# A change to a kernel

A Trainium2 kernel in Tile. Each change is traced through the code before it is run; then its result is given, and at the end why.

## The inputs

From the reference program:

~~~python
kernel_name = 'mk_prb_d1_jaxref_r4_7dc0e7'
~~~

The reference program's inputs, by name, type and shape:

~~~text
L0_attn_inputs_q: float32 [1, 4096, 256]
L0_attn_wq: float32 [256, 256]
L0_attn_bq: float32 [256]
L0_attn_aq: float32 [1]
L0_attn_wk: float32 [256, 256]
L0_attn_bk: float32 [256]
L0_attn_ak: float32 [1]
L0_attn_wv: float32 [256, 256]
L0_attn_bv: float32 [256]
L0_attn_av: float32 [1]
L0_attn_wo: float32 [256, 256]
L0_attn_bo: float32 [256]
L0_ffn_wqkv: float32 [2, 256, 1536]
L0_ffn_q_scale: float32 [2, 64]
L0_ffn_k_scale: float32 [2, 64]
L0_ffn_wo: float32 [2, 512, 256]
L0_ffn_ln_g: float32 [2, 256]
L0_ffn_ln_b: float32 [2, 256]
L0_ffn_w1: float32 [2, 256, 1364]
L0_ffn_b1: float32 [2, 1364]
L0_ffn_w2: float32 [2, 682, 256]
L0_ffn_b2: float32 [2, 256]
~~~

## The kernel

This version passes the check below. Parts that the changes do not touch are left out, as marked.

~~~python
import math
from contextlib import ExitStack
import numpy as np
import concourse.bass as bass
import concourse.tile as tile
from concourse import mybir
from concourse.masks import make_identity
from concourse._compat import with_exitstack
F32 = mybir.dt.float32
BF = mybir.dt.bfloat16
I32 = mybir.dt.int32
AF = mybir.ActivationFunctionType
ALU = mybir.AluOpType
AX = mybir.AxisListType
PSUM = bass.MemoryType.PSUM
DRAM = bass.MemoryType.DRAM
S, D, H, DH = 4096, 256, 16, 16
NT = S // 128
NG = S // 512
EPS = 1e-5
FH, FD, WIN, INNER, HID = 8, 64, 128, 512, 682
DEPTH = 2
GT = 256
NGF = S // GT
BIG = -1.0e30
QPARTS = (0, 0, 1, 1, 0, 2, 1, 2)
KPARTS = (0, 1, 0, 1, 2, 0, 2, 1)
LNC = float(np.log(np.sqrt(np.float32(D)) / np.log(np.float32(1 + D))))
EXPLN = "natural_log_exp_and_others"
LAG = 4
R_BUFS = 6
U_BUFS = 2
PRO_LIVE = 6
FFN_SHARE = 1.03
FFN_PRIO = -130
GELU_PRIO = 100
MAX_PRIO = 200
@with_exitstack
def tile_yat_attention_and_local_ffn(ctx: ExitStack, tc: tile.TileContext, io, out):
    nc = tc.nc
    (x, wq, bq, aq, wk, bk, ak, wv, bv, av, wo, bo, wqkv, q_scale, k_scale, fwo, ln_g, ln_b,
     w1, b1, w2, b2, tables, cpack, lmask, spread) = io
    V, A, G, T = nc.vector, nc.scalar, nc.gpsimd, nc.tensor
    cp = ctx.enter_context(tc.tile_pool(name="const", bufs=1))
    dp = ctx.enter_context(tc.tile_pool(name="dram", bufs=1, space=DRAM))
    ps_s = ctx.enter_context(tc.tile_pool(name="ps_s", bufs=3, space=PSUM))
    ps_v = ctx.enter_context(tc.tile_pool(name="ps_v", bufs=1, space=PSUM))
    ps_f = ctx.enter_context(tc.tile_pool(name="ps_f", bufs=1, space=PSUM))
    hq = ctx.enter_context(tc.tile_pool(name="hq", bufs=2))
    A.preload_act_table_set(EXPLN)
    vh = [hq.tile([128, NT, 17], F32, name=f"vh{i}", bufs=1) for i in range(2)]
    for v_ in vh:
        G.memset(v_[:, :, 16:17], 1.0)
    neg1 = cp.tile([3, 128], BF, name="neg1")
    G.memset(neg1, -1.0)
    pav = ps_v.tile([128, 512], F32, name="pv")
    V.memset(pav, 0.0)
    ident = cp.tile([128, 128], F32, name="ident")
    make_identity(nc, ident)
    consts = cp.tile([128, 32 + 17], F32, name="consts")
    nc.sync.dma_start(consts, cpack)
    blk16 = consts[:, 0:32].rearrange("p (c h) -> p c h", c=2)
    sred = consts[:, 32:49]
    one1 = cp.tile([128, 1], F32, name="one1")
    G.memset(one1, 1.0)
    floor = cp.tile([128, 1], F32, name="floor")
    G.memset(floor, 1.0e-9)
    tiny = cp.tile([128, 1], F32, name="tiny")
    G.memset(tiny, 1.0e-37)
    nhalf = cp.tile([128, NT, H], F32, name="nhalf")
    cneg = cp.tile([128, NT, H], F32, name="cneg")
    q_d = [[dp.tile([3, 128, S], BF, name=f"{m}_d{c}") for c in range(2)] for m in "qk"]
    v_d = dp.tile([S, D], F32, name="v_d")
    xres_d = [[dp.tile([GT, D], F32, name=f"xres{l}_{g}") for g in range(NGF)] for l in range(2)]
    xT_d = [[dp.tile([D, GT], F32, name=f"xT{l}_{g}") for g in range(NGF)] for l in range(2)]
    ff_d = [dp.tile([GT, D], F32, name=f"ff_{g}") for g in range(NGF)]
    o_d = [dp.tile([H, 16, 512], F32, name=f"o_{g}") for g in range(NG)]
    den_d = [dp.tile([H, 512], F32, name=f"den_{g}") for g in range(NG)]
    rec_d = [dp.tile([H, 512], F32, name=f"rec_{g}") for g in range(NG)]
    loaded = {}
    def load_k(h):
        c, r = h // 8, 16 * (h % 8)
        t = hq.tile([128, S], BF, name="K")
        for i, p in enumerate(KPARTS):
            nc.sync.dma_start(t[16 * i:16 * i + 16, :], q_d[1][c][p, r:r + 16, :])
        loaded[h] = t
    def load_v(h):
        nc.sync.dma_start(vh[h % 2][:, :, 0:16], v_d[:, h * 16:h * 16 + 16].rearrange("(t p) d -> p t d", p=128))
    def load_q(h, qb):
        c, r = h // 8, 16 * (h % 8)
        t = hq.tile([128, 512], BF, name="Q")
        for i, p in enumerate(QPARTS):
            nc.sync.dma_start(t[16 * i:16 * i + 16, :], q_d[0][c][p, r:r + 16, qb * 512:(qb + 1) * 512])
        loaded[h, qb] = t
    def exp_exact(t, pool):
        z, n_, p_ = (pool.tile([128, 3], F32, name=f"ex{i}") for i in range(3))
        e_ = pool.tile([128, 3], I32, name="exi")
        V.tensor_scalar(z, t, LNC, None, ALU.mult)
        V.tensor_scalar(n_, z, 1.0 / math.log(2.0), 12582912.0, ALU.mult, ALU.add)
        V.tensor_scalar(n_, n_, 12582912.0, None, ALU.subtract)
        V.scalar_tensor_tensor(z, n_, -0.693359375, z, ALU.mult, ALU.add)
        V.scalar_tensor_tensor(z, n_, 2.12194440e-4, z, ALU.mult, ALU.add)
        V.tensor_scalar(p_, z, 1.0 / 40320, 1.0 / 5040, ALU.mult, ALU.add)
        for d in (720, 120, 24, 6, 2, 1, 1):
            V.tensor_tensor(p_, p_, z, ALU.mult)
            V.tensor_scalar(p_, p_, 1.0 / d, None, ALU.add)
        V.tensor_scalar(e_, n_, 8388608.0, 1065353216.0, ALU.mult, ALU.add)
        V.tensor_tensor(t, p_, e_.bitcast(F32), ALU.mult)
    with tc.tile_pool(name="pro", bufs=1) as pp, tc.tile_pool(name="pro2", bufs=2) as p2, \
            tc.tile_pool(name="pro3", bufs=PRO_LIVE) as p3:
        X = pp.tile([128, NT, D], F32, name="X")
        xv = x.rearrange("o (t p) c -> p (o t) c", p=128)
        for i in range(NG):
            nc.sync.dma_start(X[:, 4 * i:4 * i + 4], xv[:, 4 * i:4 * i + 4])
        W, bs, sc, nsc, wn = {}, {}, {}, {}, {}
        scs = pp.tile([128, 3], F32, name="scs")
        nscs = pp.tile([128, 3], F32, name="nscs")
        for nm, w, a in (("k", wk, ak), ("q", wq, aq), ("v", wv, av)):
            W[nm] = pp.tile([128, 2, D], F32, name=f"w{nm}")
            nc.scalar.dma_start(W[nm], w.rearrange("(k p) n -> p k n", p=128))
            sc[nm] = scs[:, "kqv".index(nm):"kqv".index(nm) + 1]
            nc.scalar.dma_start(sc[nm], a.rearrange("(o n) -> o n", o=1).broadcast_to([128, 1]))
        for nm, b in (("k", bk), ("q", bq)):
            bs[nm] = pp.tile([128, 2], F32, name=f"b{nm}")
            nc.scalar.dma_start(bs[nm], b.rearrange("(c p) -> p c", p=128))
        bs["v"] = pp.tile([128, D], F32, name="bv")
        nc.scalar.dma_start(bs["v"], bv.rearrange("(o n) -> o n", o=1).broadcast_to([128, D]))
        ones = pp.tile([128, 128], F32, name="ones")
        G.memset(ones, 1.0)
        st = pp.tile([128, NT, 6], F32, name="st")
        mv = pp.tile([128, NT, 2], F32, name="mv")
        ve = pp.tile([128, NT], F32, name="ve")
        rs = pp.tile([128, NT], F32, name="rs")
        tm = pp.tile([128, NT], F32, name="tm")
        xsq = pp.tile([128, NT], F32, name="xsq")
        ns = {}
        XT = pp.tile([128, 2, S], F32, name="XT")
        XSQ = pp.tile([128, S], F32, name="XSQ")
        normed = set()
        def norm(g):
            ts = slice(4 * g, 4 * g + 4)
            for t in range(4 * g, 4 * g + 4):
                V.bn_stats(st[:, t, :], X[:, t, :])
                V.bn_aggr(mv[:, t, :], st[:, t, :])
            V.tensor_scalar(ve[:, ts], mv[:, ts, 1], EPS, None, ALU.add)
            A.activation(rs[:, ts], ve[:, ts], AF.Ln)
            A.activation(rs[:, ts], rs[:, ts], AF.Exp, scale=-0.5)
            yield
            V.tensor_tensor(tm[:, ts], rs[:, ts], rs[:, ts], ALU.mult)
            V.tensor_tensor(tm[:, ts], tm[:, ts], ve[:, ts], ALU.mult)
            V.tensor_scalar(tm[:, ts], tm[:, ts], -0.5, 1.5, ALU.mult, ALU.add)
            V.tensor_tensor(rs[:, ts], rs[:, ts], tm[:, ts], ALU.mult)
            V.tensor_tensor(tm[:, ts], rs[:, ts], rs[:, ts], ALU.mult)
            V.scalar_tensor_tensor(xsq[:, ts], mv[:, ts, 1], float(D), tm[:, ts], ALU.mult, ALU.mult)
            V.tensor_scalar(xsq[:, ts], xsq[:, ts], EPS, None, ALU.add)
            for t in range(4 * g, 4 * g + 4):
                V.tensor_scalar(X[:, t, :], X[:, t, :], mv[:, t, 0:1], rs[:, t:t + 1], ALU.subtract, ALU.mult)
            pt = ps_s.tile([128, 2, 512], F32, name="pt")
            for t in range(4):
                for c in range(2):
                    T.transpose(pt[:, c, t * 128:(t + 1) * 128], X[:, 4 * g + t, c * 128:(c + 1) * 128], ident)
            yield
            gs = slice(g * 512, (g + 1) * 512)
            A.copy(XT[:, :, gs], pt)
            for z in range(2):
                f = 2 * g + z
# ... lines 167 to 169 left out
            pt = ps_s.tile([128, 512], F32, name="pt")
            for t in range(4):
                T.matmul(pt[:, t * 128:(t + 1) * 128], lhsT=xsq[:, 4 * g + t:4 * g + t + 1].broadcast_to([128, 128]),
                         rhs=ident, start=True, stop=True)
            A.copy(XSQ[:, gs], pt)
            normed.add(g)
        def neg_recip(t):
            e = p3.tile([128, 2, 512], F32, name="e", bufs=3)
            A.activation(e, t, AF.Ln, bias=floor)
            A.activation(e, e, AF.Exp, scale=-1.0)
            yield
            V.tensor_tensor(t, t, e, ALU.mult)
            V.scalar_tensor_tensor(t, t, 2.0, e, ALU.subtract, ALU.mult)
        def yat_qk(nm, g):
            m = "qk".index(nm)
            gs = slice(g * 512, (g + 1) * 512)
            ps = ps_s.tile([128, 2, 512], F32, name="pt")
            for c in range(2):
                for k in range(2):
                    T.matmul(ps[:, c], lhsT=W[nm][:, k, c * 128:(c + 1) * 128], rhs=XT[:, k, gs],
                             start=k == 0, stop=k == 1)
            yield
            y = p3.tile([128, 2, 512], F32, name="y")
            A.activation(y, ps, AF.Square)
            t = p3.tile([128, 2, 512], F32, name="yt")
            V.scalar_tensor_tensor(t, ps, -2.0, XSQ[:, gs].unsqueeze(1).broadcast_to([128, 2, 512]), ALU.mult, ALU.add)
            yield
            for c in range(2):
                A.activation(t[:, c], t[:, c], AF.Relu, bias=wn[nm][:, c:c + 1])
            yield from neg_recip(t)
            V.tensor_tensor(y, y, t, ALU.mult)
            yield
            for c in range(2):
                A.activation(y[:, c], y[:, c], AF.Identity, bias=bs[nm][:, c:c + 1], scale=nsc[nm])
            pb = p2.tile([128, 2, 3, 512], BF, name="pb")
            V.tensor_copy(pb[:, :, 0], y)
            V.tensor_tensor(t, y, pb[:, :, 0], ALU.subtract)
            yield
            A.copy(pb[:, :, 1], t)
            V.tensor_tensor(pb[:, :, 2], t, pb[:, :, 1], ALU.subtract)
            for c in range(2):
                nc.sync.dma_start(q_d[m][c].rearrange("s p n -> p s n")[:, :, gs], pb[:, c])
            A.activation(y, y, AF.Square)
            yield
            pn = ps_f.tile([H, 512], F32, name="pf")
            for c in range(2):
                T.matmul(pn, lhsT=blk16[:, c], rhs=y[:, c], start=c == 0, stop=c == 1)
            yield
            if nm == "k":
                ns[g] = p2.tile([H, 512], F32, name="ns", bufs=3)
                A.copy(ns[g], pn)
                if g == NG - 1:
                    load_q(0, 0)
                    load_k(0)
                return
            V.tensor_tensor(ns[g], ns[g], pn, ALU.add)
            yield
            pn = ps_f.tile([128, 4, H], F32, name="pf")
            for j in range(4):
                T.transpose(pn[:, j], ns[g][:, j * 128:(j + 1) * 128], ident[0:H, 0:H])
            yield
            V.tensor_scalar(nhalf[:, 4 * g:4 * g + 4], pn, 0.5, None, ALU.mult)
            V.tensor_scalar(cneg[:, 4 * g:4 * g + 4], pn, EPS, -0.25, ALU.add, ALU.mult)
        def yat_v(g):
            ps = ps_s.tile([128, 4, D], F32, name="pt")
            for j in range(4):
                for k in range(2):
                    T.matmul(ps[:, j], lhsT=XT[:, k, (4 * g + j) * 128:(4 * g + j + 1) * 128], rhs=W["v"][:, k],
                             start=k == 0, stop=k == 1)
            yield
            y = p3.tile([128, 4, D], F32, name="y")
            A.activation(y, ps, AF.Square)
            t = p3.tile([128, 4, D], F32, name="yt")
            V.scalar_tensor_tensor(t, ps, -2.0, wn["v"].unsqueeze(1).broadcast_to([128, 4, D]), ALU.mult, ALU.add)
            yield
            for j in range(4):
                A.activation(t[:, j], t[:, j], AF.Relu, bias=xsq[:, 4 * g + j:4 * g + j + 1])
            yield from neg_recip(t.rearrange("p t d -> p (t d)").rearrange("p (a b) -> p a b", a=2))
            V.tensor_tensor(y, y, t, ALU.mult)
            V.scalar_tensor_tensor(y, y, nsc["v"], bs["v"].unsqueeze(1).broadcast_to([128, 4, D]), ALU.mult, ALU.add)
            nc.sync.dma_start(v_d[g * 512:(g + 1) * 512, :].rearrange("(t p) d -> p t d", p=128), y)
        first = norm(0)
        next(first)
        next(first)
        for nm in "kqv":
            sqw = p2.tile([128, 2, D], F32, name="sqw")
            A.activation(sqw, W[nm], AF.Square)
            pt = ps_s.tile([128, D], F32, name="pt")
            if nm == "v":
                wn[nm] = pp.tile([128, D], F32, name="wnv")
                for k in range(2):
                    T.matmul(pt, lhsT=ones, rhs=sqw[:, k], start=k == 0, stop=k == 1)
                A.copy(wn[nm], pt)
            else:
                wn[nm] = pp.tile([128, 2], F32, name=f"wn{nm}")
                for c in range(2):
                    for k in range(2):
                        T.matmul(pt[:, c:c + 1], lhsT=sqw[:, k, c * 128:(c + 1) * 128], rhs=ones[:, 0:1],
                                 start=k == 0, stop=k == 1)
                V.tensor_copy(wn[nm], pt[:, 0:2])
        exp_exact(scs, pp)
        V.tensor_scalar(nscs, scs, -1.0, None, ALU.mult)
        for i, nm in enumerate("kqv"):
            V.tensor_scalar(bs[nm], bs[nm], sc[nm], None, ALU.mult)
            nsc[nm] = nscs[:, i:i + 1]
        todo = [(None, first), (None, norm(1))]
        todo += [(0, yat_qk("k", 0))]
        for g in range(NG):
            if g + 2 < NG:
                todo.append((None, norm(g + 2)))
            if g + 1 < NG:
                todo.append((g + 1, yat_qk("k", g + 1)))
            todo += [(g, yat_qk("q", g)), (g, yat_v(g))]
        live = []
        while todo or live:
            while todo and len(live) < PRO_LIVE:
                live.append(todo.pop(0))
            for it in list(live):
                if it[0] is not None and it[0] not in normed:
                    continue
                try:
# ... lines 291 to 293 left out
    hr = ctx.enter_context(tc.tile_pool(name="hr", bufs=R_BUFS))
    hu = ctx.enter_context(tc.tile_pool(name="hu", bufs=U_BUFS))
    hp = ctx.enter_context(tc.tile_pool(name="hp", bufs=2))
    fw = ctx.enter_context(tc.tile_pool(name="fw", bufs=1))
    fa = ctx.enter_context(tc.tile_pool(name="fa", bufs=1))
    fb = ctx.enter_context(tc.tile_pool(name="fb", bufs=2))
    msk = fw.tile([128, 2, 256], F32, name="msk")
    nc.sync.dma_start(msk, lmask.rearrange("b p n -> p b n"))
    kT = fa.tile([128, 4, 3, 128], F32, name="kT")
    va = fa.tile([128, 3, INNER], F32, name="va")
    ut = fw.tile([64, 512], F32, name="ut")
    G.memset(ut, 1.0)
    def ffn():
        for l in range(DEPTH):
            wqkv_s = fw.tile([128, 2, 3 * INNER], F32, name="wqkv_s")
            nc.sync.dma_start(wqkv_s, wqkv[l].rearrange("(k p) n -> p k n", p=128))
            fwo_s = fw.tile([128, 4, D], F32, name="fwo_s")
            nc.sync.dma_start(fwo_s, fwo[l].rearrange("(k p) n -> p k n", p=128))
            w1_s = fw.tile([128, 2, 2 * HID], F32, name="w1_s")
            nc.sync.dma_start(w1_s, w1[l].rearrange("(k p) n -> p k n", p=128))
            w2_s = fw.tile([128, 6, D], F32, name="w2_s")
# ... lines 315 to 317 left out
            b1_s = fw.tile([128, 2, 6], F32, name="b1_s")
# ... lines 319 to 323 left out
            lngb = fw.tile([128, 2, 2], F32, name="lngb")
            nc.sync.dma_start(lngb[:, 0], ln_g[l].rearrange("(c p) -> p c", p=128))
            nc.sync.dma_start(lngb[:, 1], ln_b[l].rearrange("(c p) -> p c", p=128))
            scl = fw.tile([128, 4, FD], F32, name="scl")
            for i, s_ in enumerate((q_scale, k_scale)):
                for z in range(2):
                    nc.sync.dma_start(scl[:, 2 * i + z], s_[l:l + 1, :].broadcast_to([128, FD]))
            xlast = None
            G.memset(kT[:, :, 2], 0.0)
            G.memset(va[:, 2], 0.0)
            def fetch(g):
                hT = fa.tile([128, 2, GT], F32, name="hT")
                nc.sync.dma_start(hT[:, 0], xT_d[l][g][0:128, :])
                nc.sync.dma_start(hT[:, 1, 1:GT], xT_d[l][g][128:256, 0:GT - 1])
                if g:
                    nc.sync.dma_start(hT[:, 1, 0:1], xT_d[l][g - 1][128:256, GT - 1:GT])
                else:
                    G.memset(hT[:, 1, 0:1], 0.0)
                tab = fa.tile([128, 2, 4, FD], F32, name="tab")
                nc.sync.dma_start(tab, tables[g * GT:(g + 1) * GT].rearrange("(t p) f d -> p t f d", p=128))
                return hT, tab
            def rotated(src, tb, qr):
                s3 = src.rearrange("p (h d) -> p h d", h=FH)
                for z in range(2):
                    o, w = (0, 9) if z == 0 else (32, 8)
                    dst = qr[:, o:o + 128 * w].rearrange("p (f h d) -> p f h d", f=2, d=FD)[:, :, 0:FH, 0:32]
                    V.tensor_tensor(dst, s3[:, :, 32 * z:32 * z + 32].unsqueeze(1).broadcast_to([128, 2, FH, 32]),
                                    tb[:, :, 32 * z:32 * z + 32].unsqueeze(2).broadcast_to([128, 2, FH, 32]), ALU.mult)
            def turned(qr, dst):
                pt = ps_f.tile([128, 4, 128], F32, name="pf")
                for c in range(4):
                    for f in range(2):
                        o = 544 * f + c * 128
                        T.matmul(pt[:, c], lhsT=qr[:, o:o + 128], rhs=ident, is_transpose=True, start=f == 0, stop=f == 1)
                A.copy(dst, pt)
            nxt = fetch(0)
            for g in range(NGF):
                hT, tab = nxt
                xres = fa.tile([128, 2, D], F32, name="xres")
# ... lines 363 to 365 left out
                qT = fa.tile([128, 4, GT], F32, name="qT")
                rn = fb.tile([128, 2, 2, FH], F32, name="rn")
                for i in (1, 0):
                    for b in range(2):
                        slot = (2 * g + b) % 3
                        pq = ps_f.tile([128, INNER], F32, name="pf")
# ... lines 372 to 374 left out
                        sq = fa.tile([128, INNER], F32, name="fsq")
                        A.activation(sq, pq, AF.Square)
                        qr = fb.tile([128, 1152], F32, name="qr")
                        if i == 0:
                            rotated(pq, tab[:, b, 0:2], qr)
                        V.tensor_reduce(rn[:, i, b], sq.rearrange("p (h d) -> p h d", h=FH), AX.X, ALU.add)
                        if i == 1:
                            A.activation(rn[:, 1, b], rn[:, 1, b], AF.Ln, bias=tiny)
# ... lines 383 to 397 left out
                for b in range(2):
                    pv = ps_f.tile([128, INNER], F32, name="pf")
# ... lines 400 to 406 left out
                if g % 2 == 0:
                    xm = fa.tile([128, 4, D], F32, name="xm")
                oT = qT
                def looked(c):
                    P = fb.tile([128, 2, 2, 256], F32, name="P")
                    mx = fb.tile([128, 4], F32, name="mx")
                    for e in range(2):
                        r = 64 * e
                        pss = ps_f.tile([128, 2, 256], F32, name="pf")
# ... lines 416 to 431 left out
                    m3 = fb.tile([128, 3, 4], BF, name="fm3")
                    md = fb.tile([128, 4], F32, name="fmd")
# ... lines 434 to 437 left out
                    mT = fb.tile([3, 128, 4], BF, name="qr")
# ... lines 439 to 441 left out
                def summed(c):
                    P, mT = held.pop(c)
                    pT = []
                    for e in range(2):
                        pp_ = ps_f.tile([128, 4, 128], F32, name="pf")
# ... lines 447 to 452 left out
                        pT.append(fb.tile([128, 4, 128], F32, name="pT"))
                        A.activation(pT[e], pp_, AF.Exp, scale=-1.0)
                        yield 480, 0, 640
                    po = ps_f.tile([128, 2, GT], F32, name="pf")
                    for z in (1, 0):
                        for i, (j0, j1) in enumerate(((1, 3), (0, 1), (3, 4))):
                            for e in range(2):
                                lv = one1.broadcast_to([128, 64]) if z else \
                                    va[:, (2 * g + (0, -1, 1)[i]) % 3, (2 * c + e) * 64:(2 * c + e + 1) * 64]
                                o0 = 128 * (i == 2)
                                T.matmul(po[64 * e:64 * e + 64, z, o0:o0 + 128 * (j1 - j0)], lhsT=lv,
                                         rhs=pT[e][:, j0:j1].rearrange("p j n -> p (j n)"), start=i == 0, stop=i == 2)
                        if z:
                            inv = fa.tile([128, GT], F32, name="fsq")
                            A.activation(inv, po[:, 1], AF.Ln)
                            A.activation(inv, inv, AF.Exp, scale=-1.0)
                    V.tensor_tensor(oT[:, c], po[:, 0], inv, ALU.mult)
                    yield 570, 330, 1500
# ... lines 471 to 476 left out
                pw = ps_f.tile([128, 2, D], F32, name="pf")
                for b in range(2):
                    for c in range(4):
                        T.matmul(pw[:, b], lhsT=oT[:, c, b * 128:(b + 1) * 128], rhs=fwo_s[:, c], start=c == 0, stop=c == 3)
                    if b == 0:
                        yield 0, 0, 1720
                V.tensor_tensor(xm[:, 2 * (g % 2):2 * (g % 2) + 2], pw, xres, ALU.add)
                yield 0, 600, 1720
                if g % 2 == 0:
                    continue
                xh = fa.tile([128, 4, D], F32, name="gg")
                nc.sync.dma_start(xh[:, :, 0:128], xm[:, :, 0:128])
                nc.sync.dma_start(xh[1:128, :, 128:256], xm[0:127, :, 128:256])
                nc.sync.dma_start(xh[0:1, 1:4, 128:256], xm[127:128, 0:3, 128:256])
                if xlast is not None:
                    nc.sync.dma_start(xh[0:1, 0, 128:256], xlast)
                else:
                    G.memset(xh[0:1, 0, 128:256], 0.0)
                xlast = fa.tile([1, 128], F32, name="xlast")
                nc.sync.dma_start(xlast, xm[127:128, 3, 128:256])
                yield 0, 0, 0
                st = fa.tile([128, 4, 6], F32, name="fst")
                mv = fa.tile([128, 4, 2], F32, name="fmv")
# ... lines 500 to 502 left out
                rstd = fa.tile([128, 4], F32, name="frs")
                V.tensor_scalar(rstd, mv[:, :, 1], EPS, None, ALU.add)
                A.activation(rstd, rstd, AF.Ln)
                A.activation(rstd, rstd, AF.Exp, scale=-0.5)
                yield 200, 1800, 0
                hn = fa.tile([128, 4, D], F32, name="qT")
                for t in range(4):
                    V.tensor_scalar(hn[:, t], xh[:, t], mv[:, t, 0:1], rstd[:, t:t + 1], ALU.subtract, ALU.mult)
                yield 0, 1100, 0
                h2 = fa.tile([128, 2, 512], F32, name="h2")
                for c in range(2):
                    ph = ps_f.tile([128, 512], F32, name="pf")
                    for t in range(4):
                        T.transpose(ph[:, t * 128:(t + 1) * 128], hn[:, t, c * 128:(c + 1) * 128], ident)
                    V.tensor_scalar(h2[:, c], ph, lngb[:, 0, c:c + 1], lngb[:, 1, c:c + 1], ALU.mult, ALU.add)
                    yield 0, 650, 430
                gg = fa.tile([128, 6, 512], F32, name="gg")
                def up(s_, m):
                    mw = 128 if m < 5 else 42
                    pm = ps_f.tile([128, 512], F32, name="pf")
                    for k in range(2):
                        T.matmul(pm[0:mw], lhsT=w1_s[:, k, s_ * HID + m * 128:s_ * HID + m * 128 + mw],
                                 rhs=h2[:, k], start=k == 0, stop=k == 1)
                    return mw, pm
                for m in (5, 0, 1, 2, 3, 4):
                    mw, pm = up(1, m)
                    V.tensor_scalar(gg[0:mw, m], pm[0:mw], b1_s[0:mw, 1, m:m + 1], None, ALU.add)
                    yield 0, 650, 1720
                with tc.high_priority(offset=GELU_PRIO):
# ... lines 532 to 537 left out
                for m in range(6):
                    mw, pm = up(0, m)
                    dst = gg[:, m] if m < 5 else ut[0:42]
                    V.scalar_tensor_tensor(dst, pm[0:mw], b1_s[0:mw, 0, m:m + 1], gg[0:mw, m], ALU.add, ALU.mult)
                    yield 0, 650, 1720
                xo = fa.tile([128, 4, D], F32, name="qT")
                for z in range(2):
                    pw = ps_f.tile([128, 2, D], F32, name="pf")
                    for j in range(2):
                        t = 2 * z + j
                        for m in range(5):
                            T.matmul(pw[:, j], lhsT=gg[:, m, t * 128:(t + 1) * 128], rhs=w2_s[:, m], start=m == 0, stop=False)
                        T.matmul(pw[:, j], lhsT=ut[0:43, t * 128:(t + 1) * 128], rhs=w2_s[0:43, 5], start=False, stop=True)
                        if j == 0:
                            yield 0, 0, 2580
                    V.tensor_tensor(xo[:, 2 * z:2 * z + 2], pw, xm[:, 2 * z:2 * z + 2], ALU.add)
                    yield 0, 600, 2580
                if l < DEPTH - 1:
                    xoT = fa.tile([128, 2, 512], F32, name="h2")
                    for c in range(2):
                        ph = ps_f.tile([128, 512], F32, name="pf")
                        for t in range(4):
                            T.transpose(ph[:, t * 128:(t + 1) * 128], xo[:, t, c * 128:(c + 1) * 128], ident)
                        V.tensor_copy(xoT[:, c], ph)
                        yield 0, 600, 430
# ... lines 563 to 566 left out
                else:
                    for z in range(2):
                        xres = fa.tile([128, 2, D], F32, name="xres")
                        f = g - 1 + z
                        nc.sync.dma_start(xres, x[0, f * GT:(f + 1) * GT].rearrange("(t p) c -> p t c", p=128))
                        V.tensor_tensor(xo[:, 2 * z:2 * z + 2], xo[:, 2 * z:2 * z + 2], xres, ALU.add)
                        nc.sync.dma_start(ff_d[f].rearrange("(t p) c -> p t c", p=128), xo[:, 2 * z:2 * z + 2])
                    yield 0, 1200, 0
    tiles = [(h, qt) for h in range(H) for qt in range(NT)]
    quads = [(h, qb) for h in range(H) for qb in range(NT // 4)]
    state = {}
    load_v(0)
    mode = {}
    load = [0.0, 0.0]
    def paired(n):
        if n not in mode:
            mode[n] = load[0] > load[1]
            load[0] += 5400 if mode[n] else 7200
            load[1] += 6230 if mode[n] else 4660
        return mode[n]
    def scores(n):
        i, half = divmod(n, 2)
        h, qt = tiles[i]
        if half == 0 and qt == 4 and h + 1 < H:
            load_k(h + 1)
            load_v(h + 1)
        if half == 0 and qt % 4 == 0 and i // 4 + 1 < len(quads):
            load_q(*quads[i // 4 + 1])
        if half == 0:
            state[i] = hp.tile([128, 2], F32, name="mm", bufs=4)
        r_ = hr.tile([128, 2048], F32, name="r")
        Q, K = loaded[h, qt // 4], loaded[h]
        for z in range(2):
            if z:
                yield
            o = half * 2048 + z * 1024
            ps = ps_s.tile([128, 1024], F32, name="pt")
            for j in range(2):
                T.matmul(ps[:, j * 512:(j + 1) * 512], lhsT=Q[:, (qt % 4) * 128:(qt % 4 + 1) * 128],
                         rhs=K[:, o + j * 512:o + (j + 1) * 512], start=True, stop=True)
            A.activation(r_[:, z * 1024:z * 1024 + 1024], ps, AF.Square)
        V.tensor_scalar(r_, r_, nhalf[:, qt, h:h + 1], 0.5 * EPS, ALU.subtract, ALU.subtract)
        u = hu.tile([128, 2048], F32, name="u")
        state[i, half] = r_, u
        if paired(n):
            V.tensor_tensor(u[:, 0:1024], r_[:, 0:1024], r_[:, 1024:2048], ALU.mult)
    def positive(n):
        i, half = divmod(n, 2)
        r_, u = state[i, half]
        if paired(n):
            V.tensor_scalar(u[:, 1024:2048].bitcast(I32), u[:, 0:1024].bitcast(I32), 0x7FFFFFFF, None, ALU.bitwise_and)
        else:
            V.tensor_scalar(u.bitcast(I32), r_.bitcast(I32), 0x7FFFFFFF, None, ALU.bitwise_and)
    def recip(n):
        i, half = divmod(n, 2)
        h, qt = tiles[i]
        mm = state[i]
        r_, u = state[i, half]
        if paired(n):
            z = u[:, 1024:2048]
            A.activation(z, z, AF.Ln)
            A.activation(z, z, AF.Exp, scale=-2.0)
            V.scalar_tensor_tensor(z, z, cneg[:, qt, h:h + 1], u[:, 0:1024], ALU.mult, ALU.mult)
            scale = 1.0
            rv = r_.rearrange("p (s n) -> p s n", s=2)
            zv = z.unsqueeze(1).broadcast_to([128, 2, 1024])
        else:
            A.activation(u, u, AF.Ln)
            A.activation(u, u, AF.Exp, scale=-2.0)
            rv, zv, scale = r_, u, cneg[:, qt, h:h + 1]
        with tc.high_priority(offset=MAX_PRIO):
            V.tensor_tensor_reduce(rv, rv, zv, scale, mm[:, 0:1] if half else -3.0e38, ALU.mult, ALU.max,
                                   mm[:, half:half + 1])
            if half:
                m3 = hp.tile([128, 3], BF, name="m3")
                G.tensor_copy(m3[:, 0:1], mm[:, 1:2])
                G.tensor_tensor(m3[:, 1:2], mm[:, 1:2], m3[:, 0:1], ALU.subtract)
                md = hp.tile([128, 1], F32, name="md")
                G.tensor_tensor(md, mm[:, 1:2], m3[:, 0:1], ALU.subtract)
                G.tensor_tensor(m3[:, 2:3], md, m3[:, 1:2], ALU.subtract)
                mT = hp.tile([3, 128], BF, name="mT", bufs=3)
                for c_ in range(3):
                    nc.sync.dma_start(mT[c_:c_ + 1, :], m3[:, c_:c_ + 1])
                state[i, "m"] = mT
    def soft(i, half):
        h, qt = tiles[i]
        n = 2 * i + half
        r_ = state.pop((i, half))[0]
        swap = paired(n)
        for z in range(2):
            pt = ps_s.tile([128, 1024], F32, name="pt")
            for b in range(2):
                o = 1024 * z + 512 * b
                T.matmul(pt[:, 512 * b:512 * b + 512].rearrange("p (s n) -> p s n", s=4), lhsT=neg1,
                         rhs=state[i, "m"].unsqueeze(1).broadcast_to([3, 4, 128]), start=True, stop=False)
                for j in range(4):
                    T.matmul(pt[:, 512 * b + j * 128:512 * b + (j + 1) * 128], lhsT=r_[:, o + j * 128:o + (j + 1) * 128],
                             rhs=ident, is_transpose=True, start=False, stop=j == 3)
            pe = hp.tile([128, 1024], F32, name="pe", bufs=2)
            A.activation(pe, pt, AF.Exp)
            yield
            flush()
            pend.append((i, half, z, swap, pe))
        if half == 1:
            state.pop(i)
    pend = []
    def flush():
        while pend:
            i, half, z, swap, pe = pend.pop()
            h, qt = tiles[i]
            for j in range(8):
                kt = half * 16 + ((1 - z) if swap else z) * 8 + j
                first = half == 0 and z == 0 and j < 4
                last = half == 1 and z == 1 and j >= 4
                T.matmul(pav[32 * (j % 4):32 * (j % 4) + 17, (qt % 4) * 128:(qt % 4) * 128 + 128], lhsT=vh[h % 2][:, kt, :],
                         rhs=pe[:, j * 128:(j + 1) * 128], start=first, stop=last)
            if half == 1 and z == 1:
                row_done(h, qt)
    def row_done(h, qt):
        if qt % 4 != 3:
            return
        ob = hp.tile([128, 512], F32, name="ob", bufs=1)
        A.copy(ob, pav)
        if (h, qt) == tiles[-1]:
            last_rows(ob)
            return
        pr = ps_f.tile([17, 512], F32, name="pf")
        T.matmul(pr, lhsT=sred, rhs=ob, start=True, stop=True)
        orow = hp.tile([17, 512], F32, name="ob", bufs=1)
        A.copy(orow, pr)
        nc.sync.dma_start(o_d[qt // 4][h], orow[0:16])
        nc.sync.dma_start(den_d[qt // 4][h:h + 1, :], orow[16:17])
        if h == H - 1:
            if qt < NT - 1:
                finals.append(final(qt // 4))
            if qt == NT - 9:
                finals.append(final(NG - 1))
    pace = [0.0]
    def cost(a_, d_, p_):
        return p_ + 0.1 * (a_ + d_)
    fsteps = {(680, 700, 1720): 4, (0, 1900, 0): 4, (480, 0, 860): 8, (680, 2000, 1720): 4, (0, 600, 1720): 6,
              (0, 690, 860): 16, (480, 0, 640): 16, (0, 600, 430): 1, (570, 330, 1500): 8, (0, 0, 1720): 2,
# ... lines 709 to 713 left out
    def fstep():
        if not fdone[0]:
            try:
                with tc.high_priority(offset=FFN_PRIO):
                    a_, d_, p_ = next(ff)
                load[0] += a_
                load[1] += d_
                pace[0] -= cost(a_, d_, p_)
            except StopIteration:
                fdone[0] = True
    late = {}
    def late_load():
        late["wo"] = fw.tile([128, 2, D], F32, name="fwo_s")
        nc.sync.dma_start(late["wo"], wo.rearrange("(k p) n -> p k n", p=128))
        late["bo"] = fw.tile([1, D], F32, name="w2_s")
        nc.sync.dma_start(late["bo"], bo.rearrange("(o n) -> o n", o=1))
        late["spread"] = fw.tile([H, 2, 128], F32, name="wqkv_s")
        nc.sync.dma_start(late["spread"], spread.rearrange("h (c p) -> h c p", c=2))
        late["wo_last"] = fw.tile([16, D], F32, name="scl")
        nc.sync.dma_start(late["wo_last"], wo[D - 16:D, :])
        late["one"] = fw.tile([1, 128], F32, name="w1_s")
        G.memset(late["one"], 1.0)
    ov = out.rearrange("o (t p) c -> p (o t) c", p=128)
    finals = []
    def final(g):
        if not late:
            late_load()
        nh = H if g < NG - 1 else H - 1
        hw = 16 * (nh - 8)
        dn = fb.tile([128, 64], F32, name="pT")
        nc.sync.dma_start(dn[0:8 * nh], den_d[g][0:nh].rearrange("h (a n) -> (h a) n", a=8))
        on = fa.tile([128, 2, 512], F32, name="h2")
        nc.sync.dma_start(on[:, 0], o_d[g][0:8].rearrange("h d n -> (h d) n"))
        nc.sync.dma_start(on[0:hw, 1], o_d[g][8:nh].rearrange("h d n -> (h d) n"))
        fin = fa.tile([128, 4, D], F32, name="qT" if g < NG - 1 else "xm")
# ... lines 749 to 752 left out
        de = fa.tile([H, 512], F32, name="gg")
        nc.sync.dma_start(de[0:nh], rec_d[g][0:nh])
        yield
        for c, w in enumerate((128, hw)):
            pd = ps_f.tile([128, 512], F32, name="pf")
            T.matmul(pd[0:w], lhsT=late["spread"][0:nh, c, 0:w], rhs=de[0:nh], start=True, stop=True)
            V.tensor_tensor(on[0:w, c], on[0:w, c], pd[0:w], ALU.mult)
            yield
        for t2 in range(2):
            pw = ps_f.tile([128, 2, D], F32, name="pf")
            for t in range(2):
                for c, w in enumerate((128, hw)):
                    T.matmul(pw[:, t], lhsT=on[0:w, c, (2 * t2 + t) * 128:(2 * t2 + t + 1) * 128],
                             rhs=late["wo"][0:w, c], start=c == 0, stop=False)
                T.matmul(pw[:, t], lhsT=late["one"], rhs=late["bo"], start=False, stop=True)
            V.tensor_tensor(fin[:, 2 * t2:2 * t2 + 2], fin[:, 2 * t2:2 * t2 + 2], pw, ALU.add)
            yield
        if g < NG - 1:
            nc.sync.dma_start(ov[:, 4 * g:4 * g + 4], fin)
        else:
            late["fin"] = fin
    def last_rows(ob):
# ... lines 775 to 777 left out
        pr = ps_s.tile([128, 1024], F32, name="pt")
        for z, lv in ((1, sred[:, 16:17].broadcast_to([128, 16])), (0, sred[:, 0:16])):
            T.matmul(pr[0:16, 512 * z:512 * z + 512], lhsT=lv, rhs=ob, start=True, stop=True)
        iv = fa.tile([16, 512], F32, name="h2")
        V.reciprocal(iv, pr[0:16, 512:1024])
        on = fa.tile([16, 512], F32, name="gg")
        V.tensor_tensor(on, pr[0:16, 0:512], iv, ALU.mult)
        pw = ps_s.tile([128, 4, D], F32, name="pt")
        for t2 in range(2):
            for t in (2 * t2, 2 * t2 + 1):
                T.matmul(pw[:, t], lhsT=on[:, t * 128:(t + 1) * 128], rhs=late["wo_last"], start=True, stop=True)
            V.tensor_tensor(fin[:, 2 * t2:2 * t2 + 2], fin[:, 2 * t2:2 * t2 + 2], pw[:, 2 * t2:2 * t2 + 2], ALU.add)
            nc.sync.dma_start(ov[:, NT - 4 + 2 * t2:NT - 2 + 2 * t2], fin[:, 2 * t2:2 * t2 + 2])
    def step():
        if not fdone[0]:
            pace[0] += share
            while pace[0] > 0.0 and not fdone[0]:
                fstep()
        elif finals:
            try:
                next(finals[0])
            except StopIteration:
                finals.pop(0)
    NS = 2 * len(tiles)
# ... lines 802 to 823 left out
    half = np.arange(0, FD, 2, dtype=f)
# ... lines 825 to 838 left out
    blk16 = np.concatenate([p[:, None] // 16 + 8 * c == np.arange(16)[None, :] for c in range(2)], 1)
# ... lines 840 to 844 left out
    spread = np.ascontiguousarray(blk16.reshape(128, 2, 16).transpose(2, 1, 0).reshape(16, 256)).astype(f)
    return {"tables": tables, "cpack": cpack, "lmask": lmask, "spread": spread}
_INS = ["L0_attn_inputs_q", "L0_attn_wq", "L0_attn_bq", "L0_attn_aq", "L0_attn_wk", "L0_attn_bk", "L0_attn_ak",
        "L0_attn_wv", "L0_attn_bv", "L0_attn_av", "L0_attn_wo", "L0_attn_bo", "L0_ffn_wqkv", "L0_ffn_q_scale",
        "L0_ffn_k_scale", "L0_ffn_wo", "L0_ffn_ln_g", "L0_ffn_ln_b", "L0_ffn_w1", "L0_ffn_b1", "L0_ffn_w2", "L0_ffn_b2"]
_OUTS = [((1, S, D), "float32")]
def kernel(**inputs):
# ... lines 852 to 859 left out
    for name, a in given:
        arrays[f"in_{name}_dram"] = a
        args.append(nc.dram_tensor(f"in_{name}_dram", a.shape, _mybir.dt.from_np(a.dtype), kind="ExternalInput").ap())
    outs = []
    for i, (shape, dtype) in enumerate(_OUTS):
        dt = _mybir.dt.from_np(_np.dtype(dtype))
        outs.append(nc.dram_tensor(f"out_{i}_dram", shape, dt, kind="ExternalOutput").ap())
# ... lines 867 to 872 left out
~~~

## The check

Each version is built for the chip and then run in the instruction-level simulator with its race detector on. The run must end, and the outputs must be finite and agree with the reference within bounds. A version can fail by a data race, a semaphore race, a deadlock, NaN or inf, wrong values, a read of memory that it has not written, or a refusal by the build. The simulator fills memory that was never written with NaN and refuses most reads of bytes that still belong to an earlier tile. Tile gives a tile its slot at its first write; tiles of one tag take their slots in the order in which the code first writes them, while other ready work may be reordered; a deadlock over slots is found when the kernel is built. The race detector takes semaphore waits and drains, with what follows from them, as order. Queue order serves between TensorE's matmuls and transposes, except in the row-tile case below; on another engine it does not order a compute instruction's write after an earlier compute instruction's read, whatever the distance. It also counts as data races, when nothing orders them, two engines on one PSUM bank and 32-partition quadrant, reads included; two matmuls from different row tiles of one tiling mode into one bank and quadrant; and two Pool instructions in which different Q7 cores both read or both write the same 16 partitions, the cores being counted from each operand's start partition. A wait on an engine's compute instruction covers its earlier compute instructions. Most reads of SBUF or PSUM bytes last written under another tensor's name are refused, padding included.

## Change 1, to the kernel above

~~~diff
--- before.py
+++ after.py
@@ -67,8 +67,6 @@
     G.memset(floor, 1.0e-9)
     tiny = cp.tile([128, 1], F32, name="tiny")
     G.memset(tiny, 1.0e-37)
-    nhalf = cp.tile([128, NT, H], F32, name="nhalf")
-    cneg = cp.tile([128, NT, H], F32, name="cneg")
     q_d = [[dp.tile([3, 128, S], BF, name=f"{m}_d{c}") for c in range(2)] for m in "qk"]
     v_d = dp.tile([S, D], F32, name="v_d")
     xres_d = [[dp.tile([GT, D], F32, name=f"xres{l}_{g}") for g in range(NGF)] for l in range(2)]
@@ -127,6 +125,8 @@
         nc.scalar.dma_start(bs["v"], bv.rearrange("(o n) -> o n", o=1).broadcast_to([128, D]))
         ones = pp.tile([128, 128], F32, name="ones")
         G.memset(ones, 1.0)
+        spr = pp.tile([H, 2, 128], F32, name="spr")
+        nc.sync.dma_start(spr, spread.rearrange("h (c p) -> h c p", c=2))
         st = pp.tile([128, NT, 6], F32, name="st")
         mv = pp.tile([128, NT, 2], F32, name="mv")
         ve = pp.tile([128, NT], F32, name="ve")
@@ -201,6 +201,42 @@
             yield
             for c in range(2):
                 A.activation(y[:, c], y[:, c], AF.Identity, bias=bs[nm][:, c:c + 1], scale=nsc[nm])
+            A.activation(t, y, AF.Square)
+            yield
+            pn = ps_f.tile([H, 512], F32, name="pf")
+            for c in range(2):
+                T.matmul(pn, lhsT=blk16[:, c], rhs=t[:, c], start=c == 0, stop=c == 1)
+            yield
+            if nm == "k":
+                ns[g] = p2.tile([H, 512], F32, name="ns", bufs=3)
+                A.copy(ns[g], pn)
+            else:
+                V.tensor_tensor(ns[g], ns[g], pn, ALU.add)
+                yield
+                pn = ps_f.tile([128, 4, H], F32, name="pf")
+                for j in range(4):
+                    T.transpose(pn[:, j], ns[g][:, j * 128:(j + 1) * 128], ident[0:H, 0:H])
+                nn, z, w = (p2.tile([128, 4, H], F32, name=f"nn{i}") for i in range(3))
+                V.tensor_scalar(nn, pn, 0.5, 0.5 * EPS, ALU.mult, ALU.add)
+                A.activation(z, nn, AF.Ln)
+                A.activation(z, z, AF.Exp, scale=-0.5)
+                yield
+                V.tensor_tensor(w, z, z, ALU.mult)
+                V.tensor_tensor(w, w, nn, ALU.mult)
+                V.tensor_scalar(w, w, -0.5, 1.5, ALU.mult, ALU.add)
+                V.tensor_tensor(z, z, w, ALU.mult)
+                pn = ps_f.tile([H, 512], F32, name="pf")
+                for j in range(4):
+                    T.transpose(pn[:, j * 128:(j + 1) * 128], z[:, j], ident)
+                yield
+                zs = p2.tile([H, 512], F32, name="zs")
+                A.copy(zs, pn)
+                yield
+                ps = ps_s.tile([128, 2, 512], F32, name="pt")
+                for c in range(2):
+                    T.matmul(ps[:, c], lhsT=spr[:, c], rhs=zs, start=True, stop=True)
+                yield
+                V.tensor_tensor(y, y, ps, ALU.mult)
             pb = p2.tile([128, 2, 3, 512], BF, name="pb")
             V.tensor_copy(pb[:, :, 0], y)
             V.tensor_tensor(t, y, pb[:, :, 0], ALU.subtract)
@@ -209,27 +245,9 @@
             V.tensor_tensor(pb[:, :, 2], t, pb[:, :, 1], ALU.subtract)
             for c in range(2):
                 nc.sync.dma_start(q_d[m][c].rearrange("s p n -> p s n")[:, :, gs], pb[:, c])
-            A.activation(y, y, AF.Square)
-            yield
-            pn = ps_f.tile([H, 512], F32, name="pf")
-            for c in range(2):
-                T.matmul(pn, lhsT=blk16[:, c], rhs=y[:, c], start=c == 0, stop=c == 1)
-            yield
-            if nm == "k":
-                ns[g] = p2.tile([H, 512], F32, name="ns", bufs=3)
-                A.copy(ns[g], pn)
-                if g == NG - 1:
-                    load_q(0, 0)
-                    load_k(0)
-                return
-            V.tensor_tensor(ns[g], ns[g], pn, ALU.add)
-            yield
-            pn = ps_f.tile([128, 4, H], F32, name="pf")
-            for j in range(4):
-                T.transpose(pn[:, j], ns[g][:, j * 128:(j + 1) * 128], ident[0:H, 0:H])
-            yield
-            V.tensor_scalar(nhalf[:, 4 * g:4 * g + 4], pn, 0.5, None, ALU.mult)
-            V.tensor_scalar(cneg[:, 4 * g:4 * g + 4], pn, EPS, -0.25, ALU.add, ALU.mult)
+            if nm == "k" and g == NG - 1:
+                load_q(0, 0)
+                load_k(0)
         def yat_v(g):
             ps = ps_s.tile([128, 4, D], F32, name="pt")
             for j in range(4):
@@ -605,7 +623,7 @@
                 T.matmul(ps[:, j * 512:(j + 1) * 512], lhsT=Q[:, (qt % 4) * 128:(qt % 4 + 1) * 128],
                          rhs=K[:, o + j * 512:o + (j + 1) * 512], start=True, stop=True)
             A.activation(r_[:, z * 1024:z * 1024 + 1024], ps, AF.Square)
-        V.tensor_scalar(r_, r_, nhalf[:, qt, h:h + 1], 0.5 * EPS, ALU.subtract, ALU.subtract)
+        V.tensor_scalar(r_, r_, 1.0, None, ALU.subtract)
         u = hu.tile([128, 2048], F32, name="u")
         state[i, half] = r_, u
         if paired(n):
@@ -626,24 +644,24 @@
             z = u[:, 1024:2048]
             A.activation(z, z, AF.Ln)
             A.activation(z, z, AF.Exp, scale=-2.0)
-            V.scalar_tensor_tensor(z, z, cneg[:, qt, h:h + 1], u[:, 0:1024], ALU.mult, ALU.mult)
+            V.scalar_tensor_tensor(z, z, -0.5, u[:, 0:1024], ALU.mult, ALU.mult)
             scale = 1.0
             rv = r_.rearrange("p (s n) -> p s n", s=2)
             zv = z.unsqueeze(1).broadcast_to([128, 2, 1024])
         else:
             A.activation(u, u, AF.Ln)
             A.activation(u, u, AF.Exp, scale=-2.0)
-            rv, zv, scale = r_, u, cneg[:, qt, h:h + 1]
+            rv, zv, scale = r_, u, -0.5
         with tc.high_priority(offset=MAX_PRIO):
-            V.tensor_tensor_reduce(rv, rv, zv, scale, mm[:, 0:1] if half else -3.0e38, ALU.mult, ALU.max,
-                                   mm[:, half:half + 1])
+            V.tensor_tensor_reduce(rv, rv, zv, scale, -3.0e38, ALU.mult, ALU.max, mm[:, half:half + 1])
             if half:
                 m3 = hp.tile([128, 3], BF, name="m3")
-                G.tensor_copy(m3[:, 0:1], mm[:, 1:2])
-                G.tensor_tensor(m3[:, 1:2], mm[:, 1:2], m3[:, 0:1], ALU.subtract)
-                md = hp.tile([128, 1], F32, name="md")
-                G.tensor_tensor(md, mm[:, 1:2], m3[:, 0:1], ALU.subtract)
-                G.tensor_tensor(m3[:, 2:3], md, m3[:, 1:2], ALU.subtract)
+                md = hp.tile([128, 2], F32, name="md")
+                G.tensor_scalar(md[:, 0:1], mm[:, 0:1], mm[:, 1:2], None, ALU.max)
+                G.tensor_copy(m3[:, 0:1], md[:, 0:1])
+                G.tensor_tensor(m3[:, 1:2], md[:, 0:1], m3[:, 0:1], ALU.subtract)
+                G.tensor_tensor(md[:, 1:2], md[:, 0:1], m3[:, 0:1], ALU.subtract)
+                G.tensor_tensor(m3[:, 2:3], md[:, 1:2], m3[:, 1:2], ALU.subtract)
                 mT = hp.tile([3, 128], BF, name="mT", bufs=3)
                 for c_ in range(3):
                     nc.sync.dma_start(mT[c_:c_ + 1, :], m3[:, c_:c_ + 1])
~~~

### Trace

1. Hunks in order.
 - Constants: `nhalf` and `cneg` (2048 B per partition each) go.
 - Prologue: `spr` [16, 2, 128] in `pp`, loaded from `spread`.
 - `yat_qk`: the norm work moves ahead of the split. New tags in `p2` are `nn0`, `nn1`, `nn2` (256 B, two slots) and `zs` (2048 B, two slots). There is one more `pf` and one more `pt` tile per q group; y is multiplied by `ps` for q. `load_q`/`load_k` move to the end of the k generator.
 - `scores`: subtracts 1.0 instead of `nhalf` and 0.5·EPS.
 - `recip`: -0.5 replaces `cneg`; the maximum chain through `mm[:, 0:1]` goes; Pool takes the maximum; `md` has 2 columns.

2. Algebra. Let c = (N+EPS)/2, where N is the content of `ns[g]`. The former value was r = s² - c, and the final product was cneg/r with cneg = -(N+EPS)/4 = -c/2. The new q is scaled by z = c^(-1/2), so s'² = s²/c, r' = s'² - 1, and -0.5/r' = -0.5c/(s² - c). This is the same real number. `V.tensor_scalar(nn, pn, 0.5, 0.5 * EPS, ALU.mult, ALU.add)` gives c, and `w = 1.5 - 0.5·z²·nn` is the right Newton step. The formula holds.

3. Shapes. `z[:, j]` is [128, 16]; its transpose fills `pn[:, j*128:(j+1)*128]` of [16, 512], one bank. `spr[:, c]` is [16, 128], and `zs` is [16, 512], so `ps[:, c]` is [128, 512], one bank. `spread` comes from `blk16.reshape(128, 2, 16).transpose(2, 1, 0)`, so entry [h, c, p] is 1 where p//16 + 8c = h, matching the channel order in y. For h=0, c=0 it covers p=0..15; for h=15, c=1, p=112..127. `V.tensor_tensor(y, y, ps, ALU.mult)` has one PSUM input, as the Trainium skill's PSUM page requires. Operands are legal.

4. First reads. `spr` is written whole by its DMA; `nn`, `z`, `w` by full writes before reads; `zs` by `A.copy(zs, pn)`. `t` is fully rewritten by the Square, read by the matmul, then rewritten by the subtraction, in an order Tile tracks. Nothing unwritten is read.

5. Do the slots of `pf` (one) and `pt` (three) close a cycle? For q(0): `pn` is read by the addition, the second by the `nn` scaling, the third by `A.copy(zs, pn)`. The last needs a `zs` slot. An older `zs` is released by its two matmuls, which need a `pt` slot; `pt` holders are drained by ACT or DVE into y, yt, XT, XSQ, `wn` or the product. None of those drains needs a `pf` tile: y and yt have six slots against at most six live generators. A middle q(4) and the last q(7) run the same chain. For `ns`, k(g+3) enters after q(g) is several rounds ahead; q(g)'s transposes come two rounds past k's write position, so three slots suffice. The e tag is unchanged. No cycle appears.

6. Moved loads. `load_q(0, 0)` at the end of k(7) reads q block 0, whose writes by q(0) come much earlier in code. `load_k(0)` follows k(7)'s own `pb` DMAs. Tile records the DRAM dependencies. Closed by code order.

7. Space in the prologue, in bytes. X and XT 65536, XSQ 16384, W 6144, `wnv` and `bv` 2048, ones and statistics about 2048, y and yt 49152, e 12288, pb 12288, sqw 4096, ns 6144, new tags 1536 + 4096 + 1024 = 6656. That is about 182784. Outside: vh 4352, K and Q 18432, ident, neg1, consts and scalars about 1000. The total is about 206600, plus a few hundred bytes of tiny tiles, against about 208 KiB. It fits by somewhat over 5 KiB. The later phase gains 4 KiB.

8. Pool tail. `G.tensor_scalar(md[:, 0:1], mm[:, 0:1], mm[:, 1:2], None, ALU.max)` reads both columns, each written by its reduction. All operands start at partition 0, so each core stays on its own 16 partitions. The split then reads `md[:, 0:1]` and uses `md[:, 1:2]` as scratch. Tile supplies the waits; removing the chain from half 0 to half 1 removes only a data dependency. Nothing races.

9. Can r' be exactly zero? Formerly r was (s² - nhalf) - 0.5·EPS. Near the singularity the first subtraction is exact and gives a multiple of the unit in the last place of s². With s² near 100 that unit is 2^-17 = 7.6e-6, and with s² near 1 it is 6e-8 or 1.2e-7; 5e-6 as an fp32 constant is not a multiple of either. So the old r could not be zero at those magnitudes: a zero first difference left -5e-6.

10. Now `V.tensor_scalar(r_, r_, 1.0, None, ALU.subtract)` subtracts 1.0 from fp32 s'². EPS has been absorbed into z. If the matmul gives |s'| = 1.0 in fp32, Square gives 1.0 and r' is 0. Unpaired: `positive` gives u = 0, Ln yields -inf, Exp with scale -2 yields +inf, and the reduction forms 0·inf = NaN. Paired: the product is 0, z is inf, and `z*-0.5*u[:, 0:1024]` is again inf·0. No bias guards this Ln, unlike `bias=tiny` or `bias=floor` elsewhere.

11. How probable is a hit? There are 16·4096·4096 = 2.7e8 scores. A value of s' near 1 rounds to exactly 1.0 from a window of about 9e-8, so expected hits are about 24 times the density of s' at 1. If all s' are far below 1 there are none. The inputs are not set out numerically. The code, however, keeps a sign through `positive` on every tile, splits q and k into three bf16 parts each with eight products, and splits the maximum into three; this care suits data crossing the pole s² = c. With weights of order one, q is about 1.4 per channel, s about 30 and c about 100, so s' has mean near 3 and spread near 2: density around 0.1, a few hits. With weights near 1/16 and biases near zero, q is about 0.01 and no hit is possible.

12. Accuracy otherwise. Scaling q adds a few roundings of 1e-7 before the split, comparable with those already in the scores. Rows near the pole are sensitive, but the former version had such rows too.

13. Weighing. Slots, space, races and operands close. The one open fault is the loss of the separate 0.5·EPS that kept r off zero; it depends on data, yet over 2.7e8 scores a modest density suffices. The forecast is a NaN from `Ln` of zero, with a pass nearly as likely if the scores stay below the pole.

Verdict before the run: it produces NaN or inf (chance of passing: 46 in 100).

### Result

The version produced NaN or inf.

~~~text
NonfiniteError: dt.float32@u_35511_set+1024:[[2048, 128], [1, 1024]]_acted has 1 nonfinite elements, 0.000762939453125%
~~~

## Trying a fix

Step 10's paired case: `u_35511_set+1024`, 1024 wide, is `z = u[:, 1024:2048]`, and 0.000762939453125% is one of 128·1024 elements after ACT. The bare `1.0` subtraction in `scores` gave the zero. It needs a second, sub-ulp subtraction, serving both branches and keeping the sign.

~~~diff
--- before.py
+++ after.py
@@ -624,5 +624,5 @@
                          rhs=K[:, o + j * 512:o + (j + 1) * 512], start=True, stop=True)
             A.activation(r_[:, z * 1024:z * 1024 + 1024], ps, AF.Square)
-        V.tensor_scalar(r_, r_, 1.0, None, ALU.subtract)
+        V.tensor_scalar(r_, r_, 1.0, 1.0e-8, ALU.subtract, ALU.subtract)
         u = hu.tile([128, 2048], F32, name="u")
         state[i, half] = r_, u
~~~

Near 1.0 the first difference is exact and a multiple of 2^-24, about 6e-8, so subtracting 1e-8 never yields zero. Two such values in a pair multiply to 1e-16, and Exp gives 1e32, finite. The largest score is 5e7. No slot, byte or dependency is added. The remaining risk is accuracy: rounding of the scaled q can flip the side of the pole for a few scores, as it could before. Chance of passing: 75 in 100.

The patched version passed the check.

The pass confirms that the added 1.0e-8 closes the fault in the simulator; the patched version was not run on a chip. It is a cure, since the argument of `Ln` itself changes, and one line serves the paired and unpaired branches. No overlap and no part of the change is given up, but the pole moves by 1e-8. The pass does not show how often scores change side or how large they become.

## Why change 1 failed

The deciding rule, from the code, is that nothing keeps the argument of an unbiased `Ln` off zero. Before the change the second operand `0.5 * EPS`, subtracted after `nhalf`, left about -5e-6 where the first difference cancelled.

On a chip the harm rests on the constant that `Ln` gives for zero: the Trainium skill's page on ScalarE says that ±0 takes a per-function special result and that exp of +Inf is +Inf. If that constant is -inf, the same product of zero and infinity follows.

The trace in hindsight. Step 10 decided it, and its paired case is the reported one; step 9 named what had protected the line. Step 5 contains false words: "q(g)'s transposes come two rounds past k's write position"; one `yield` lies between the addition into `ns[g]`, which stands where k writes it, and the transposes.

The density in step 11 was a guess, since the inputs are not set out; the result settles that at least one score falls on the pole. The slot, space and race conclusions are consistent with the patched version passing with the same lines.

To carry over. When a normalisation turns a subtracted per-row value and a separate epsilon into the constant 1.0, check whether fp32 can now cancel to exactly zero before an unbiased `Ln`, and count how many scores may land there.
